# A change to a kernel

A Trainium2 kernel in Tile for eight cores. Each change is traced through the code before it is run; then its result is given, and at the end why.

## The inputs

From the reference program:

~~~python
kernel_name = 'mk_adaln_d1_jaxref_r8_c0a7a7'
~~~

The reference program's inputs, by name, type and shape, before any split over the cores:

~~~text
L0_attn_qkv: bfloat16 [4, 512, 256]
L0_attn_in_proj: bfloat16 [768, 256]
L0_attn_in_proj_bias: bfloat16 [768]
L0_attn_out_w: bfloat16 [256, 256]
L0_attn_out_b: bfloat16 [256]
L0_attn_alibi_slopes: bfloat16 [16]
L0_ffn_gate_w: bfloat16 [8, 256]
L0_ffn_w1: bfloat16 [704, 256]
L0_ffn_w3: bfloat16 [704, 256]
L0_ffn_w2: bfloat16 [256, 704]
L0_ffn_a1: bfloat16 [8, 16, 256]
L0_ffn_b1: bfloat16 [8, 704, 16]
L0_ffn_a3: bfloat16 [8, 16, 256]
L0_ffn_b3: bfloat16 [8, 704, 16]
L0_ffn_a2: bfloat16 [8, 16, 704]
L0_ffn_b2: bfloat16 [8, 256, 16]
L0_c: bfloat16 [4, 256]
L0_wmod: bfloat16 [256, 1536]
~~~

## The kernel

This version passes the check below.

~~~python
import ml_dtypes
import numpy as np
from concourse import bass, mybir
F = mybir.dt.float32
B = mybir.dt.bfloat16
U = mybir.dt.uint32
ALU = mybir.AluOpType
AF = mybir.ActivationFunctionType
NEG = -1.0e30
NEG2 = -1.0e18
SAFE = 1.0
AX = mybir.AxisListType
ET = mybir.EngineType
I = mybir.dt.int32
NWARM = 13
W1, W2, W4, W5, W6 = 2, 2, 2, 15, 8
def input_shard_spec():
    return {
        "L0_attn_qkv": (("core_a", "core_b"), None, None),
        "L0_c": (("core_a", "core_b"), None),
    }
def _bf(a):
    return np.ascontiguousarray(a).astype(ml_dtypes.bfloat16)
def _tables():
    i = np.arange(128)
    kq = np.zeros((2, 36, 768), np.float32)
    aug = np.zeros((36, 2, 16, 32), np.float32)
    order = ((0, 1, 3, 2), (1, 0, 2, 3))
    for h in range(2):
        kq[h, 0, :] = 1.0
        for s in range(4):
            kq[h, 32, s * 128 : s * 128 + 128] = 128 * order[h][s]
            kq[h, 33, s * 128 : s * 128 + 128] = i
            if s % 2 == 0:
                q0 = 512 + s * 64
                kq[h, 32, q0 : q0 + 128] = 128 * order[h][s]
                kq[h, 33, q0 : q0 + 128] = i
        kq[h, 34, 512:640] = 1.0
        kq[h, 35, 512:768] = 1.0
        if h == 0:
            kq[h, 34, 128:256] = NEG2
        else:
            kq[h, 35, 384:512] = NEG2
    aug[32, 0, :, 18] = -1.0
    aug[33, 0, :, 19] = -1.0
    aug[32, 1, :, 16] = 1.0
    aug[33, 1, :, 17] = 1.0
    aug[34, :, :, 20] = 1.0
    aug[35, :, :, 21] = 1.0
    eidx = np.broadcast_to((np.arange(128) // 16).astype(np.float32)[None, :], (128, 128))
    ones_eo = np.zeros((128, 2, 32), np.float32)
    ones_eo[:, 0, :16] = 1.0
    ones_eo[:, 1, 16:] = 1.0
    sel = np.zeros((128, 2, 128), np.float32)
    hi = np.float32(_bf(np.float32(1e-10)))
    for p in range(2):
        sel[16 * p :: 32, p, :] = hi
        sel[16 * p + 1 :: 32, p, :] = np.float32(1e-10) - hi
    tab = np.concatenate([eidx, ones_eo.reshape(128, 64), sel.reshape(128, 256)], axis=1)
    return _bf(kq), _bf(aug.reshape(36, 1024)), _bf(tab)
def kernel(tc, ins, outs):
    with tc.sbuf_pool(name="sb", bufs=1) as sb, tc.sbuf_pool(name="wk", bufs=2) as wk, tc.psum_pool(
        name="ps", bufs=1
    ) as ps:
        with tc.manual_schedule():
            _body(tc, ins, outs, sb, wk, ps)
def _body(tc, ins, outs, sb, wk, ps):
    nc = tc.nc
    out = outs[0]
    x = ins["L0_attn_qkv"]
    in_proj = ins["L0_attn_in_proj"]
    pbias = ins["L0_attn_in_proj_bias"]
    out_w = ins["L0_attn_out_w"]
    out_b = ins["L0_attn_out_b"]
    slopes = ins["L0_attn_alibi_slopes"]
    gate_w = ins["L0_ffn_gate_w"]
    w1, w3, w2 = ins["L0_ffn_w1"], ins["L0_ffn_w3"], ins["L0_ffn_w2"]
    a1, b1 = ins["L0_ffn_a1"], ins["L0_ffn_b1"]
    a3, b3 = ins["L0_ffn_a3"], ins["L0_ffn_b3"]
    a2, b2 = ins["L0_ffn_a2"], ins["L0_ffn_b2"]
    cin, wmod = ins["L0_c"], ins["L0_wmod"]
    kq_np, aug_np, tab_np = _tables()
    kq_d = nc.inline_tensor(kq_np, name="kq_tab")
    aug_d = nc.inline_tensor(aug_np, name="aug_tab")
    tab_d = nc.inline_tensor(tab_np, name="misc_tab")
    PE, ACT, DVE, POOL = nc.tensor, nc.scalar, nc.vector, nc.gpsimd
    nm = [0]
    slow = {}
    def b2t(shape, dt=F):
        if slow:
            slow["n"] = slow["n"] + 1
            v = slow["bufs"][slow["n"] % 2][:]
            if len(shape) == 3:
                return v.rearrange("p (a b) -> p a b", a=shape[1])
            if len(shape) == 4:
                return v.rearrange("p (a b c) -> p a b c", a=shape[1], b=shape[2])
            return v.rearrange("p (a b c d) -> p a b c d", a=shape[1], b=shape[2], c=shape[3])
        nm[0] += 1
        return ps.tile(shape, dt, name=f"pb{nm[0]}", tag="b2", bufs=3)
    def b1t(shape, dt=F):
        nm[0] += 1
        return ps.tile(shape, dt, name=f"pa{nm[0]}", tag="b1", bufs=2)
    def T(shape, name, dt=B):
        return sb.tile(shape, dt, name=name)
    def mm(o, lhsT, rhs, start, stop):
        PE.matmul(o, lhsT=lhsT, rhs=rhs, start=start, stop=stop, skip_group_check=True)
    xt = T([128, 4, 256], "xt")
    kq = T([128, 768], "kq")
    augt = T([128, 2, 16, 32], "augt")
    ipn = T([128, 6, 256], "ipn")
    wvT = T([128, 2, 256], "wvT")
    wp = T([128, 2, 2, 16, 32], "wp")
    vp = T([128, 4, 8, 96], "vp")
    zero = T([128, 512], "zero")
    epsc = T([128, 1], "epsc", F)
    lim = T([128, 2], "lim", F)
    POOL.memset(lim[:, 0:1], 1.0e-19)
    POOL.memset(lim[:, 1:2], 10.0)
    ident = T([128, 128], "ident")
    identf = T([128, 128], "identf", F)
    caus = T([128, 128], "caus")
    DVE.memset(zero[:], 0.0)
    DVE.memset(epsc[:], 1e-5)
    DVE.memset(wp[:], 0.0)
    DVE.memset(vp[:], 0.0)
    hh = nc.sync.partition_id() % 2
    xv = x[0].rearrange("(a i) d -> a i d", i=128)
    for s, tix in enumerate((hh, 1 - hh, 3 - hh, 2 + hh)):
        nc.sync.dma_start(out=xt[:, s], in_=xv[bass.ds(tix, 1)][0])
    ACT.dma_start(out=ipn[:], in_=in_proj.rearrange("(b p) d -> p b d", p=128))
    c_col = T([128, 2], "c_col")
    ACT.dma_start(out=c_col[:], in_=cin[0].rearrange("(k p) -> p k", p=128))
    wm = T([128, 2, 1536], "wm")
    wmv = wmod.rearrange("(k p) n -> p k n", p=128)
    ACT.preload_act_table_set("natural_log_exp_and_others")
    ACT.dma_start(out=wm[:, :, 0:512], in_=wmv[:, :, 0:512])
    POOL.affine_select(
        out=ident[:], in_=zero[:, 0:128], compare_op=ALU.not_equal, fill=1.0, base=0,
        pattern=[[-1, 128]], channel_multiplier=1,
    )
    POOL.memset(augt[:], 0.0)
    POOL.memset(kq[:], 0.0)
    POOL.dma_start(out=augt[0:36].rearrange("p a b c -> p (a b c)"), in_=aug_d[:, :])
    prow = T([1, 768], "prow")
    srow = T([1, 16], "srow")
    orow = T([1, 256], "orow")
    POOL.dma_start(out=prow[:], in_=pbias[None, :])
    POOL.dma_start(out=srow[:], in_=slopes[None, :])
    vb = T([128, 256], "vb")
    POOL.dma_start(out=vb[:], in_=pbias[None, 512:768].to_broadcast([128, 256]))
    nc.sync.dma_start(out=kq[0:36, :], in_=kq_d[bass.ds(hh, 1)][0])
    POOL.affine_select(
        out=caus[:], in_=zero[:, 0:128], compare_op=ALU.is_ge, fill=NEG, base=0,
        pattern=[[1, 128]], channel_multiplier=-1,
    )
    tab = T([128, 448], "tab")
    nc.sync.dma_start(out=tab[:], in_=tab_d[:, :])
    nc.sync.dma_start(out=wm[:, :, 512:1536], in_=wmv[:, :, 512:1536])
    bn_ = {}
    for nme, bt in (("b1", b1), ("b3", b3)):
        bn_[nme] = T([64, 8, 11, 16], nme + "n")
        nc.sync.dma_start(out=bn_[nme][:], in_=bt.rearrange("e (p c) r -> p e c r", c=11))
    b2n = T([64, 8, 4, 16], "b2n")
    nc.sync.dma_start(out=b2n[:], in_=b2.rearrange("e (p c) r -> p e c r", c=4))
    gwn = T([8, 256], "gwn")
    nc.sync.dma_start(out=orow[:], in_=out_b[None, :])
    nc.sync.dma_start(out=gwn[:], in_=gate_w[:, :])
    owT = T([128, 2, 256], "owT")
    w1T = T([128, 2, 704], "w1T")
    w3T = T([128, 2, 704], "w3T")
    a1T = T([128, 2, 128], "a1T")
    a3T = T([128, 2, 128], "a3T")
    w2T = T([128, 6, 256], "w2T")
    a2T = T([128, 6, 128], "a2T")
    FS = [min(f * 128, 576) for f in range(6)]
    for c in range(2):
        nc.sync.dma_start(out=owT[:, c, :], in_=out_w[:, c * 128 : (c + 1) * 128], transpose=True)
    for c in range(2):
        nc.sync.dma_start(out=w1T[:, c, :], in_=w1[:, c * 128 : (c + 1) * 128], transpose=True)
        nc.sync.dma_start(out=w3T[:, c, :], in_=w3[:, c * 128 : (c + 1) * 128], transpose=True)
    for c in range(2):
        for a, aT in ((a1, a1T), (a3, a3T)):
            nc.sync.dma_start(
                out=aT[:, c, :], in_=a.rearrange("e r d -> (e r) d")[:, c * 128 : (c + 1) * 128], transpose=True
            )
    for f, f0 in enumerate(FS):
        nc.sync.dma_start(out=w2T[:, f, :], in_=w2[:, f0 : f0 + 128], transpose=True)
        nc.sync.dma_start(
            out=a2T[:, f, :], in_=a2.rearrange("e r f -> (e r) f")[:, f0 : f0 + 128], transpose=True
        )
    av_ = augt[0:1].rearrange("p s (par a) x -> p s par a x", par=2)
    for s, c0 in ((0, 16), (1, 18)):
        for k in range(2):
            POOL.tensor_scalar(
                av_[:, s, :, :, c0 + k], srow[:].rearrange("p (a par) -> p par a", par=2), 4.0, None, ALU.mult
            )
    for s in range(2):
        POOL.tensor_copy(
            av_[:, s, :, :, 0:16],
            prow[:, s * 256 : s * 256 + 256].rearrange("p (a par d) -> p par a d", par=2, d=16),
        )
    def warm(n, w=512):
        wu = b2t([128, 512])
        for _ in range(n):
            mm(wu[:, 0:w], zero[:, 0:128], zero[:, 0:w], True, True)
    warm(NWARM)
    en = T([128, 2], "en", F)
    rs = T([128, 2], "rs", F)
    sc = T([128, 2], "sc")
    scb = T([128, 2, 128], "scb")
    st = T([128, 4, 6], "st", F)
    mv = T([128, 4, 2], "mv", F)
    lnv = T([128, 4], "lnv", F)
    rstd = T([128, 4], "rstd", F)
    xn = T([128, 4, 256], "xn")
    modc = T([128, 8], "modc", F)
    def mod_cols(dst0, m0):
        p = b1t([128, 4])
        for m in range(2):
            for c in range(2):
                for k in range(2):
                    o = (m0 + m) * 256 + c * 128
                    mm(p[:, m * 2 + c : m * 2 + c + 1], wm[:, k, o : o + 128], sc[:, k : k + 1], k == 0, k == 1)
        DVE.tensor_copy(modc[:, dst0 : dst0 + 2], p[:, 0:2])
        DVE.tensor_scalar(modc[:, dst0 + 2 : dst0 + 4], p[:, 2:4], 1.0, None, ALU.add)
    def stats(k):
        DVE.bn_stats(st[:, k, :], xt[:, k, :])
        DVE.bn_aggr(mv[:, k, :], st[:, k, :])
    def rstds(k0):
        ACT.activation(lnv[:, k0 : k0 + 2], mv[:, k0 : k0 + 2, 1], AF.Ln, bias=epsc[:])
        ACT.activation(rstd[:, k0 : k0 + 2], lnv[:, k0 : k0 + 2], AF.Exp, scale=-0.5)
    def xnorm(k):
        DVE.tensor_scalar(xn[:, k, :], xt[:, k, :], mv[:, k, 0:1], rstd[:, k : k + 1], ALU.subtract, ALU.mult)
    pw = b1t([128, 2, 512], B)
    for c in range(2):
        for b_ in range(4):
            PE.transpose(pw[:, c, b_ * 128 : b_ * 128 + 128], ipn[:, b_, c * 128 : c * 128 + 128], ident[:])
    pv = b1t([128, 2, 256], B)
    for c in range(2):
        for b_ in range(2):
            PE.transpose(pv[:, c, b_ * 128 : b_ * 128 + 128], ipn[:, 4 + b_, c * 128 : c * 128 + 128], ident[:])
    def wpcopy(eng, c, s_):
        eng(
            wp[:, c, s_].rearrange("p (par a) x -> p par a x", par=2)[:, :, :, 0:16],
            pw[:, c, s_ * 256 : s_ * 256 + 256].rearrange("p (a par d) -> p par a d", par=2, d=16),
        )
    ACT.activation(en[:], c_col[:], AF.Exp, scale=-1.0)
    stats(0)
    stats(1)
    rstds(0)
    DVE.tensor_scalar(en[:], en[:], 1.0, None, ALU.add)
    stats(2)
    DVE.reciprocal(rs[:], en[:])
    stats(3)
    rstds(2)
    DVE.tensor_tensor(out=sc[:], in0=rs[:], in1=c_col[:], op=ALU.mult)
    xnorm(0)
    xnorm(1)
    for s_ in (1, 0):
        wpcopy(ACT.copy, 0, s_)
        wpcopy(ACT.copy, 1, s_)
    xnorm(2)
    xnorm(3)
    ACT.copy(wvT[:], pv[:])
    kqT = T([128, 4, 768], "kqT")
    kT, qT = kqT[:, :, 0:512], kqT[:, :, 512:768]
    hT = T([128, 2, 512], "hT")
    hq = hT[:].rearrange("p c (t o i) -> p c t o i", t=2, o=2)
    GO = [0, 1, 2, 3]
    KQ = {}
    def kq_aug(g):
        KQ[g] = b2t([128, 2, 512])
        ws = slice(g * 4, g * 4 + 4)
        mm(KQ[g][:, 0], augt[:, 1, ws, :].rearrange("p a x -> p (a x)"), kq[:, 0:512], True, False)
        mm(KQ[g][:, 1, 0:256], augt[:, 0, ws, :].rearrange("p a x -> p (a x)"), kq[:, 512:768], True, False)
    for g in (0, 2, 1):
        kq_aug(g)
    mod_cols(0, 0)
    pT = [b1t([128, 512], B) for _ in range(2)]
    for k in range(4):
        for c in range(2):
            PE.transpose(pT[c][:, k * 128 : (k + 1) * 128], xn[:, k, c * 128 : (c + 1) * 128], ident[:])
    DVE.tensor_scalar(hT[:, 0, :], pT[0][:], modc[:, 2:3], modc[:, 0:1], ALU.mult, ALU.add)
    ACT.activation(hT[:, 1, :], pT[1][:], AF.Identity, scale=modc[:, 3:4], bias=modc[:, 1:2])
    def kqv(gi, g):
        ws = slice(g * 4, g * 4 + 4)
        p, p2 = KQ[g][:, 0], KQ[g][:, 1, 0:256]
        for c in range(2):
            mm(p, wp[:, c, 1, ws, :].rearrange("p a x -> p (a x)"), hT[:, c, :], False, c == 1)
        for c in range(2):
            mm(p2, wp[:, c, 0, ws, :].rearrange("p a x -> p (a x)"), hq[:, c, :, 0, :], False, c == 1)
        (ACT.copy if gi % 2 == 0 else DVE.tensor_copy)(
            kqT[:, g, :], KQ[g][:].rearrange("p a x -> p (a x)")[:, 0:768]
        )
    def vproj(t):
        p3 = b1t([128, 256])
        for c in range(2):
            mm(p3[:], hT[:, c, t * 128 : (t + 1) * 128], wvT[:, c, :], c == 0, c == 1)
        DVE.tensor_tensor(
            out=vp[:, t].rearrange("p a (two y) -> p a two y", y=48)[:, :, :, 0:16],
            in0=p3[:].rearrange("p (a two y) -> p a two y", two=2, y=16),
            in1=vb[:].rearrange("p (a two y) -> p a two y", two=2, y=16), op=ALU.add,
        )
    kqv(0, 0)
    kqv(1, 2)
    kq_aug(3)
    kqv(2, 1)
    kqv(3, 3)
    attT = T([128, 2, 256], "attT")
    hold = {}
    uid = [0]
    zsb = T([128, 2, 256], "zsb")
    def score(dst, u, e, par, kb, qs, start):
        G, jj = u
        j = 2 * jj + e
        mm(
            dst, kT[32 * j : 32 * j + 32, par * 2 + G, kb * 128 : (kb + 1) * 128],
            qT[32 * j : 32 * j + 32, par * 2 + G, qs], start, False,
        )
    def score_a(u, par):
        if par == 0:
            uid[0] += 1
            EA = wk.tile([128, 2, 2, 2, 256], B, name=f"EA{uid[0]}", tag="EA", bufs=3)
            EC = wk.tile([128, 2, 2, 2, 128], B, name=f"EC{uid[0]}", tag="EC", bufs=3)
            hold[u] = [EA, EC]
        A = b2t([128, 2, 2, 256])
        for kb in range(2):
            for e in range(2):
                score(A[:, e, kb, :], u, e, par, kb, slice(0, 256), kb == 0)
        for e in range(2):
            mm(A[:, e, 0, 0:128], ident[:], caus[:], False, True)
        if slow:
            for e in range(2):
                i = (par * 2 + u[0]) * 4 + 2 * u[1] + e
                for kb in range(2):
                    for t in range(2):
                        mm(A[:, e, kb, t * 128 : t * 128 + 128], slow["ones"][:], slow["dg"][:, t, i, :], False, True)
        ACT.activation(hold[u][0][:, par], A[:], AF.Exp, scale=0.25)
    def score_c(u):
        C = b2t([128, 2, 2, 2, 128])
        for par in range(2):
            for kb in range(2):
                for e in range(2):
                    score(C[:, e, par, kb, :], u, e, par, 2 + kb, slice(128, 256), par == 0 and kb == 0)
        for e in range(2):
            mm(C[:, e, :, 0, :], ident[:], caus[:].unsqueeze(1).to_broadcast([128, 2, 128]), False, True)
        if slow:
            for e in range(2):
                for par in range(2):
                    i = (par * 2 + u[0]) * 4 + 2 * u[1] + e
                    for kb in range(2):
                        mm(C[:, e, par, kb, :], slow["ones"][:], slow["dg"][:, 1, i, :], False, True)
        return C
    def exp_c(u, C):
        ACT.activation(hold[u][1][:], C[:], AF.Exp, scale=0.25)
    def zsum(u):
        G, jj = u
        EA, EC = hold[u]
        for par in range(2):
            for kb in range(4):
                for e in range(2):
                    r = slice(64 * jj + 32 * e, 64 * jj + 32 * e + 32)
                    rhs = EA[:, par, e, kb, :] if kb < 2 else EC[:, e, par, kb - 2, :]
                    mm(
                        ZS[r, G, slice(0, 256) if kb < 2 else slice(128, 256)],
                        tab[:, 128 + 32 * par : 160 + 32 * par], rhs, G == 0 and par == 0 and kb == 0, False,
                    )
                    yield
    def zcopy(u):
        G, jj = u
        r = slice(64 * jj, 64 * jj + 64)
        ACT.activation(zsb[r, G, :], ZS[r, G, :], AF.Copy, accum_out=acc[r, G : G + 1])
    def zbc(u):
        G, jj = u
        uid[0] += 1
        p = b2t([128, 2, 2, 256])
        for par in range(2):
            for e in range(2):
                r = slice(64 * jj + 32 * e, 64 * jj + 32 * e + 32)
                mm(p[:, e, par, :], tab[r, 192 + 128 * par : 320 + 128 * par], zsb[r, G, :], par == 0, par == 1)
        cc = wk.tile([128, 2, 2, 256], B, name=f"cc{uid[0]}", tag="cc")
        (ACT.copy if u == U4[3] else DVE.tensor_copy)(cc[:], p[:])
        EA, EC = hold[G, jj]
        XA = wk.tile([128, 2, 2, 2, 256], B, name=f"XA{uid[0]}", tag="XA")
        XC = wk.tile([128, 2, 2, 2, 128], B, name=f"XC{uid[0]}", tag="XC")
        for par in range(2):
            DVE.tensor_tensor(
                out=XA[:, par], in0=EA[:, par], in1=cc[:, :, par, :].unsqueeze(2).to_broadcast([128, 2, 2, 256]),
                op=ALU.max,
            )
            DVE.tensor_tensor(
                out=XC[:, :, par], in0=EC[:, :, par],
                in1=cc[:, :, par, 128:256].unsqueeze(2).to_broadcast([128, 2, 2, 128]), op=ALU.max,
            )
        hold[G, jj] += [XA, XC, cc]
    def avs(u):
        G, jj = u
        EA, EC, XA, XC, cc = hold.pop((G, jj))
        for par in range(2):
            blk = slice(32 * par, 32 * par + 32)
            for kb in range(5):
                for e in range(2):
                    j = 2 * jj + e
                    r = slice(32 * j, 32 * j + 32)
                    if kb == 4:
                        mm(AV[r, G, 0:128], v23[:, G * 4 + j, blk], cc[:, e, par, 0:128], False, par == 1)
                        yield
                        continue
                    rx = XA[:, par, e, kb, :] if kb < 2 else XC[:, e, par, kb - 2, :]
                    mm(
                        AV[r, G, slice(0, 256) if kb < 2 else slice(128, 256)], vp[:, kb, G * 4 + j, blk], rx,
                        G == 0 and par == 0 and kb == 0, False,
                    )
                    yield
    acc = T([128, 3], "acc", F)
    rzs = {}
    def recip(G):
        uid[0] += 1
        lz = wk.tile([128, 256], F, name=f"lz{uid[0]}", tag="lz")
        rz = wk.tile([128, 256], F, name=f"rz{uid[0]}", tag="rz")
        ACT.activation(lz[:], ZS[:, G, :], AF.Ln)
        ACT.activation(rz[:], lz[:], AF.Exp, scale=-1.0)
        rzs[G] = rz
    def norm(G):
        rz = rzs[G]
        DVE.tensor_tensor(out=attT[:, G, :], in0=AV[:, G, :], in1=rz[:], op=ALU.mult)
    def run(*gens):
        gens = list(gens)
        while gens:
            for g_ in list(gens):
                for _ in range(2):
                    if next(g_, 0) == 0:
                        gens.remove(g_)
                        break
    def low_layout(nme):
        bT[nme] = T([128, 704], nme + "T")
        p = b2t([128, 11, 64], B)
        for c in range(11):
            PE.transpose(p[:, c, :], bq[nme][:, c].rearrange("p e r -> p (e r)"), ident[0:64, 0:64])
        ACT.copy(bT[nme][:].rearrange("p (i c) -> p i c", c=11), p[:].rearrange("p c i -> p i c"))
    U4 = [(0, 0), (1, 0), (0, 1), (1, 1)]
    score_a(U4[0], 0)
    score_a(U4[0], 1)
    warm(W1)
    vproj(0)
    vproj(1)
    Cn = score_c(U4[0])
    exp_c(U4[0], Cn)
    warm(W2)
    vproj(2)
    vproj(3)
    bT = {}
    bq = {}
    for nme in ("b1", "b3"):
        bq[nme] = T([64, 11, 8, 16], nme + "q")
        POOL.tensor_copy(bq[nme][:], bn_[nme][:].rearrange("p e c r -> p c e r"))
    b2q = T([64, 4, 8, 16], "b2q")
    POOL.tensor_copy(b2q[:], b2n[:].rearrange("p e c r -> p c e r"))
    v23 = T([128, 8, 96], "v23")
    POOL.tensor_tensor(out=v23[:], in0=vp[:, 2], in1=vp[:, 3], op=ALU.add)
    DVE.tensor_copy(scb[:], sc[:].unsqueeze(2).to_broadcast([128, 2, 128]))
    score_a(U4[1], 0)
    DVE.tensor_copy(identf[:], ident[:])
    gg = T([128, 2, 256], "gg", F)
    gs = T([128, 2, 256], "gs", F)
    p = b1t([128, 2, 256])
    for n, m in ((0, 2), (1, 5)):
        for k in range(2):
            mm(p[:, n], scb[:, k, :], wm[:, k, m * 256 : m * 256 + 256], n == 0 and k == 0, n == 1 and k == 1)
    DVE.tensor_copy(gs[:], p[:])
    mod_cols(4, 3)
    sg = T([128, 2, 256], "sg", F)
    raw = T([128, 2, 256], "raw", F)
    POOL.tensor_scalar(sg[:], gs[:], 0.0, 0.5, ALU.is_ge, ALU.subtract)
    POOL.tensor_tensor(out=raw[:], in0=gs[:], in1=sg[:], op=ALU.mult)
    POOL.tensor_scalar(raw[:], raw[:], 0.125, 4.0, ALU.max, ALU.mult)
    POOL.tensor_tensor(out=gg[:], in0=sg[:], in1=raw[:], op=ALU.mult)
    owg = T([128, 2, 256], "owg")
    org = T([1, 256], "org")
    POOL.tensor_tensor(
        out=owg[:], in0=owT[:], in1=gg[:, 0:1, :].to_broadcast([128, 2, 256]), op=ALU.mult
    )
    POOL.tensor_tensor(out=org[:], in0=orow[:], in1=gg[0:1, 0, :], op=ALU.mult)
    POOL.memset(w2T[0:64, 5, :], 0.0)
    POOL.memset(a2T[0:64, 5, :], 0.0)
    ZS = b1t([128, 2, 256])
    AV = b1t([128, 2, 256])
    for n, u in enumerate(U4):
        nxt = U4[n + 1] if n < 3 else None
        if nxt:
            score_a(nxt, 1)
        if n >= 2:
            run(avs(U4[n - 2]), zsum(u))
        else:
            run(zsum(u))
        if nxt:
            Cn = score_c(nxt)
        zcopy(u)
        if nxt:
            exp_c(nxt, Cn)
        zbc(u)
        if n < 2:
            score_a(U4[n + 2], 0)
        if n == 3:
            low_layout("b1")
            low_layout("b3")
            run(avs(U4[2]))
            recip(0)
            recip(1)
            low_ = T([128, 512], "lowz")
            ACT.activation(low_[:], ZS[:].rearrange("p g q -> p (g q)"), AF.Exp, scale=-(2.0**61), accum_out=acc[:, 2:3])
            norm(0)
    b2r = T([128, 256], "b2r")
    gT = T([128, 2, 8], "gT", F)
    p = b2t([128, 272], B)
    for c in range(4):
        PE.transpose(p[:, c * 64 : c * 64 + 64], b2q[:, c].rearrange("p e r -> p (e r)"), ident[0:64, 0:64])
    for c in range(2):
        PE.transpose(p[:, 256 + 8 * c : 264 + 8 * c], gwn[:, c * 128 : (c + 1) * 128], ident[0:8, 0:8])
    ACT.copy(
        b2r[:].rearrange("p (i c) -> p i c", c=4), p[:, 0:256].rearrange("p (c i) -> p i c", c=4)
    )
    ACT.copy(gT[:], p[:, 256:272].rearrange("p (c e) -> p c e", c=2))
    w2g = T([128, 6, 256], "w2g")
    b2g = T([128, 256], "b2g")
    POOL.tensor_tensor(out=b2g[:], in0=b2r[:], in1=gg[:, 1, :], op=ALU.mult)
    POOL.tensor_tensor(
        out=w2g[:], in0=w2T[:], in1=gg[:, 1:2, :].to_broadcast([128, 6, 256]), op=ALU.mult
    )
    px = b2t([128, 2, 512])[:, :, 0:256]
    for t in range(2):
        mm(px[:, t], ident[:], xt[:, 2 * t, :], True, False)
        mm(px[:, t], kq[0:1, 0:128], org[:], False, False)
    fl = b2t([1, 1])
    for i in range(3):
        mm(fl[:], acc[:, i : i + 1], lim[:, i // 2 : i // 2 + 1], i == 0, i == 2)
    safe = T([1, 1], "safe", I)
    DVE.tensor_scalar(safe[:], fl[:], SAFE, None, ALU.is_le)
    ok = nc.values_load(safe[:], engines=(ET.PE, ET.Activation, ET.DVE), min_val=0, max_val=1)
    run(avs(U4[3]))
    norm(1)
    with tc.If(ok == 0, preferred_fallthrough_block=False):
        mxs = T([128, 2, 16], "mxs", F)
        dg = T([128, 2, 16, 128], "dg")
        ones = T([128, 128], "ones")
        DVE.memset(ones[:], 1.0)
        bufs2 = [b2t([128, 1024]) for _ in range(2)]
        slow.update(ones=ones, dg=dg, bufs=bufs2, n=0)
        for g in range(4):
            for j in range(4):
                Sq = b2t([128, 2, 512])
                r = slice(32 * j, 32 * j + 32)
                for t in range(2):
                    nk = 256 * (t + 1)
                    mm(Sq[:, t, 0:nk], qT[r, g, t * 128 : t * 128 + 128], kT[r, g, 0:nk], True, False)
                for t in range(2):
                    mm(Sq[:, t, t * 256 : t * 256 + 128], caus[:], ident[:], False, True)
                for t in range(2):
                    i = g * 4 + j
                    DVE.tensor_reduce(
                        out=mxs[:, t, i : i + 1], in_=Sq[:, t, 0 : 256 * (t + 1)], axis=AX.X, op=ALU.max
                    )
                    DVE.tensor_scalar(dg[:, t, i, :], ident[:], mxs[:, t, i : i + 1], -1.0, ALU.mult, ALU.mult)
        for u in U4:
            score_a(u, 0)
            score_a(u, 1)
            Cn = score_c(u)
            exp_c(u, Cn)
            run(zsum(u))
            zcopy(u)
            zbc(u)
            run(avs(u))
        for G in range(2):
            recip(G)
            norm(G)
    slow.clear()
    for t in range(2):
        mm(px[:, t], attT[:, 0, t * 128 : (t + 1) * 128], owg[:, 0, :], False, False)
    warm(W4, 256)
    x2 = T([128, 2, 256], "x2", F)
    st2 = T([128, 2, 6], "st2", F)
    mv2 = T([128, 2, 2], "mv2", F)
    lnv2 = T([128, 2], "lnv2", F)
    rstd2 = T([128, 2], "rstd2", F)
    xn2 = T([128, 2, 256], "xn2", F)
    for t in range(2):
        mm(px[:, t], attT[:, 1, t * 128 : (t + 1) * 128], owg[:, 1, :], False, True)
    warm(W5, 256)
    for t in range(2):
        DVE.bn_stats(st2[:, t, :], px[:, t])
        DVE.bn_aggr(mv2[:, t, :], st2[:, t, :])
        ACT.activation(lnv2[:, t : t + 1], mv2[:, t, 1:2], AF.Ln, bias=epsc[:])
        ACT.activation(rstd2[:, t : t + 1], lnv2[:, t : t + 1], AF.Exp, scale=-0.5)
    ACT.preload_act_table(AF.Silu)
    h2f = T([128, 2, 256], "h2f", F)
    h2T = T([128, 2, 256], "h2T")
    hp = [b1t([128, 256]) for _ in range(2)]
    for t in range(2):
        DVE.tensor_scalar(xn2[:, t, :], px[:, t], mv2[:, t, 0:1], rstd2[:, t : t + 1], ALU.subtract, ALU.mult)
        for c in range(2):
            PE.transpose(hp[c][:, t * 128 : (t + 1) * 128], xn2[:, t, c * 128 : (c + 1) * 128], identf[:])
    DVE.tensor_scalar(h2f[:, 0, :], hp[0][:], modc[:, 6:7], modc[:, 4:5], ALU.mult, ALU.add)
    ACT.activation(h2f[:, 1, :], hp[1][:], AF.Identity, scale=modc[:, 7:8], bias=modc[:, 5:6])
    DVE.tensor_copy(h2T[:, 0, :], h2f[:, 0, :])
    ACT.copy(h2T[:, 1, :], h2f[:, 1, :])
    warm(W6, 256)
    ACT.copy(x2[:], px)
    P = {}
    def base(f):
        P[f] = b2t([128, 2, 512])
        for n, wt_ in enumerate((w1T, w3T)):
            for c in range(2):
                mm(
                    P[f][:, n, :], wt_[:, c, FS[f] : FS[f] + 128],
                    h2T[:, c, :].unsqueeze(1).to_broadcast([128, 2, 256]), c == 0, False,
                )
    pg = b1t([128, 2, 8])
    for t in range(2):
        for c in range(2):
            mm(pg[:, t, :], h2f[:, c, t * 128 : (t + 1) * 128], gT[:, c, :], c == 0, c == 1)
    zp = b1t([128, 2, 256])
    for n, aT in enumerate((a1T, a3T)):
        for c in range(2):
            mm(zp[:, n, :], aT[:, c, :], h2T[:, c, :], c == 0, c == 1)
    base(0)
    lg = T([128, 2, 8], "lg", F)
    mx = T([128, 2, 8], "mx", F)
    ix = T([128, 2, 8], "ix", U)
    ixf = T([128, 2, 2], "ixf", F)
    oh = T([128, 2, 2, 128], "oh")
    MT = T([128, 2, 256], "MT")
    dd = T([128, 2], "dd", F)
    th = T([128, 2], "th", F)
    rw = T([128, 2, 2], "rw", F)
    for t in range(2):
        DVE.max(mx[:, t, :], pg[:, t, :])
        DVE.max_index(ix[:, t, :], mx[:, t, :], pg[:, t, :])
    DVE.tensor_copy(ixf[:], ix[:, :, 0:2])
    pm = b1t([128, 2, 2, 128], B)
    for s in range(2):
        for t in range(2):
            DVE.tensor_scalar(oh[:, s, t, :], tab[:, 0:128], ixf[:, t, s : s + 1], 2.0, ALU.is_equal, ALU.mult)
            PE.transpose(pm[:, s, t, :], oh[:, s, t, :], ident[:])
    DVE.tensor_copy(MT[:], pm[:].rearrange("p s t i -> p s (t i)"))
    base(1)
    base(2)
    zm = T([128, 2, 2, 256], "zm")
    for n in range(2):
        DVE.tensor_tensor(
            out=zm[:, n], in0=zp[:, n, :].unsqueeze(1).to_broadcast([128, 2, 256]), in1=MT[:], op=ALU.mult
        )
    DVE.tensor_tensor(out=dd[:], in0=mx[:, :, 1], in1=mx[:, :, 0], op=ALU.subtract)
    ACT.activation(th[:], dd[:], AF.Tanh, scale=0.5)
    DVE.tensor_scalar(rw[:, 1, :], th[:], 0.5, 0.5, ALU.mult, ALU.add)
    DVE.tensor_scalar(rw[:, 0, :], th[:], -0.5, 0.5, ALU.mult, ALU.add)
    act = T([128, 6, 512], "act")
    z2p = b1t([128, 512])
    def fin(f):
        p = P.pop(f)
        for n, nme in enumerate(("b1", "b3")):
            mm(p[:, n, :], bT[nme][:, FS[f] : FS[f] + 128], zm[:, n].rearrange("p s t -> p (s t)"), False, True)
        sl = wk.tile([128, 512], B, name=f"sl{f}", tag="sl")
        ACT.activation(sl[:], p[:, 0, :], AF.Silu)
        DVE.tensor_tensor(out=act[:, f, :], in0=p[:, 1, :], in1=sl[:], op=ALU.mult)
    def low(f):
        mm(z2p[:], a2T[:, f, :], act[:, f, :], f == 0, f == 5)
    for step in ("F0", "F1", "B3", "F2", "B4", "L0", "F3", "B5", "L1", "F4", "L2", "F5", "L3", "L4", "L5"):
        {"F": fin, "B": base, "L": low}[step[0]](int(step[1]))
    z2 = T([128, 512], "z2")
    DVE.tensor_tensor(out=z2[:], in0=z2p[:], in1=MT[:].rearrange("p s t -> p (s t)"), op=ALU.mult)
    ob = [T([128, 256], f"ob{t}") for t in range(2)]
    every = [T([128, 8, 256], f"every{t}") for t in range(2)]
    with tc.collective(replica_groups=[list(range(8))], shared_outs=[e_[:] for e_ in every], sems=2) as cc_:
        for t in range(2):
            prev = x2[:, t, :]
            for s_ in range(2):
                y = b1t([128, 256])
                v = slice(s_ * 256 + t * 128, s_ * 256 + t * 128 + 128)
                for f in range(6):
                    mm(y[:], act[:, f, v], w2g[:, f, :], f == 0, False)
                mm(y[:], z2[:, v], b2g[:], False, True)
                dst = wk.tile([128, 256], F, name=f"t1{t}", tag="t1") if s_ == 0 else ob[t]
                DVE.scalar_tensor_tensor(
                    out=dst[:], in0=y[:], scalar=rw[:, s_, t : t + 1], in1=prev, op0=ALU.mult, op1=ALU.add
                )
                prev = dst[:]
            cc_.remote_dma_broadcast_einops(every[t][:], ob[t][:], remote_sem=cc_.sems[t], repeat="R p f -> S p R f")
        for t in range(2):
            cc_.wait_inc(cc_.sems[t], 16, acquire=[every[t][:]])
            for b in range(4):
                (nc.sync if b % 2 == 0 else nc.scalar).dma_start(
                    out=out[b].rearrange("(a i) d -> i a d", i=128)[:, t * 2 : t * 2 + 2, :],
                    in_=every[t][:, 2 * b : 2 * b + 2, :] if t == 0 else every[t][:, 2 * b : 2 * b + 2, :][:, ::-1, :],
                )
~~~

## The check

Each version is built for the chip and then run in the instruction-level simulator with its race detector on. The run must end, and the outputs must be finite and agree with the reference within bounds. A version can fail by a data race, a semaphore race, a deadlock, NaN or inf, wrong values, a read of memory that it has not written, or a refusal by the build. The simulator fills memory that was never written with NaN and refuses most reads of bytes that still belong to an earlier tile. Tile gives a tile its slot at its first write; tiles of one tag take their slots in the order in which the code first writes them, while other ready work may be reordered; a deadlock over slots is found when the kernel is built.

## Change 1, to the kernel above

~~~diff
--- before.py
+++ after.py
@@ -13,6 +13,7 @@
 ET = mybir.EngineType
 I = mybir.dt.int32
 NWARM = 13
+HINT_AT = 3
 W1, W2, W4, W5, W6 = 2, 2, 2, 15, 8
 def input_shard_spec():
     return {
@@ -439,6 +440,7 @@
             PE.transpose(p[:, c, :], bq[nme][:, c].rearrange("p e r -> p (e r)"), ident[0:64, 0:64])
         ACT.copy(bT[nme][:].rearrange("p (i c) -> p i c", c=11), p[:].rearrange("p c i -> p i c"))
     U4 = [(0, 0), (1, 0), (0, 1), (1, 1)]
+    DISP = {e_: 0 for e_ in (ET.PE, ET.Activation, ET.DVE)}
     score_a(U4[0], 0)
     score_a(U4[0], 1)
     warm(W1)
@@ -498,17 +500,19 @@
         zcopy(u)
         if nxt:
             exp_c(nxt, Cn)
+        if n == HINT_AT:
+            tc.switch_hint(DISP, 2, label="smx")
         zbc(u)
         if n < 2:
             score_a(U4[n + 2], 0)
         if n == 3:
+            low_ = T([128, 512], "lowz")
+            ACT.activation(low_[:], ZS[:].rearrange("p g q -> p (g q)"), AF.Exp, scale=-(2.0**61), accum_out=acc[:, 2:3])
             low_layout("b1")
             low_layout("b3")
             run(avs(U4[2]))
             recip(0)
             recip(1)
-            low_ = T([128, 512], "lowz")
-            ACT.activation(low_[:], ZS[:].rearrange("p g q -> p (g q)"), AF.Exp, scale=-(2.0**61), accum_out=acc[:, 2:3])
             norm(0)
     b2r = T([128, 256], "b2r")
     gT = T([128, 2, 8], "gT", F)
@@ -535,14 +539,20 @@
     for i in range(3):
         mm(fl[:], acc[:, i : i + 1], lim[:, i // 2 : i // 2 + 1], i == 0, i == 2)
     safe = T([1, 1], "safe", I)
-    DVE.tensor_scalar(safe[:], fl[:], SAFE, None, ALU.is_le)
-    ok = nc.values_load(safe[:], engines=(ET.PE, ET.Activation, ET.DVE), min_val=0, max_val=1)
-    run(avs(U4[3]))
-    norm(1)
-    with tc.If(ok == 0, preferred_fallthrough_block=False):
-        mxs = T([128, 2, 16], "mxs", F)
-        dg = T([128, 2, 16, 128], "dg")
-        ones = T([128, 128], "ones")
+    DVE.tensor_scalar(safe[:], fl[:], SAFE, 0.0, ALU.is_le, ALU.is_equal)
+    bad = nc.values_load(safe[:], engines=(ET.PE, ET.Activation, ET.DVE), min_val=0, max_val=1)
+    x2 = T([128, 2, 256], "x2", F)
+    st2 = T([128, 2, 6], "st2", F)
+    mv2 = T([128, 2, 2], "mv2", F)
+    lnv2 = T([128, 2], "lnv2", F)
+    rstd2 = T([128, 2], "rstd2", F)
+    xn2 = T([128, 2, 256], "xn2", F)
+    h2f = T([128, 2, 256], "h2f", F)
+    h2T = T([128, 2, 256], "h2T")
+    mxs = T([128, 2, 16], "mxs", F)
+    dg = T([128, 2, 16, 128], "dg")
+    ones = T([128, 128], "ones")
+    def attention_exact():
         DVE.memset(ones[:], 1.0)
         bufs2 = [b2t([128, 1024]) for _ in range(2)]
         slow.update(ones=ones, dg=dg, bufs=bufs2, n=0)
@@ -573,38 +583,38 @@
         for G in range(2):
             recip(G)
             norm(G)
-    slow.clear()
-    for t in range(2):
-        mm(px[:, t], attT[:, 0, t * 128 : (t + 1) * 128], owg[:, 0, :], False, False)
-    warm(W4, 256)
-    x2 = T([128, 2, 256], "x2", F)
-    st2 = T([128, 2, 6], "st2", F)
-    mv2 = T([128, 2, 2], "mv2", F)
-    lnv2 = T([128, 2], "lnv2", F)
-    rstd2 = T([128, 2], "rstd2", F)
-    xn2 = T([128, 2, 256], "xn2", F)
-    for t in range(2):
-        mm(px[:, t], attT[:, 1, t * 128 : (t + 1) * 128], owg[:, 1, :], False, True)
-    warm(W5, 256)
-    for t in range(2):
-        DVE.bn_stats(st2[:, t, :], px[:, t])
-        DVE.bn_aggr(mv2[:, t, :], st2[:, t, :])
-        ACT.activation(lnv2[:, t : t + 1], mv2[:, t, 1:2], AF.Ln, bias=epsc[:])
-        ACT.activation(rstd2[:, t : t + 1], lnv2[:, t : t + 1], AF.Exp, scale=-0.5)
-    ACT.preload_act_table(AF.Silu)
-    h2f = T([128, 2, 256], "h2f", F)
-    h2T = T([128, 2, 256], "h2T")
-    hp = [b1t([128, 256]) for _ in range(2)]
-    for t in range(2):
-        DVE.tensor_scalar(xn2[:, t, :], px[:, t], mv2[:, t, 0:1], rstd2[:, t : t + 1], ALU.subtract, ALU.mult)
-        for c in range(2):
-            PE.transpose(hp[c][:, t * 128 : (t + 1) * 128], xn2[:, t, c * 128 : (c + 1) * 128], identf[:])
-    DVE.tensor_scalar(h2f[:, 0, :], hp[0][:], modc[:, 6:7], modc[:, 4:5], ALU.mult, ALU.add)
-    ACT.activation(h2f[:, 1, :], hp[1][:], AF.Identity, scale=modc[:, 7:8], bias=modc[:, 5:6])
-    DVE.tensor_copy(h2T[:, 0, :], h2f[:, 0, :])
-    ACT.copy(h2T[:, 1, :], h2f[:, 1, :])
-    warm(W6, 256)
-    ACT.copy(x2[:], px)
+        slow.clear()
+    def project():
+        for t in range(2):
+            mm(px[:, t], attT[:, 0, t * 128 : (t + 1) * 128], owg[:, 0, :], False, False)
+        warm(W4, 256)
+        for t in range(2):
+            mm(px[:, t], attT[:, 1, t * 128 : (t + 1) * 128], owg[:, 1, :], False, True)
+        warm(W5, 256)
+        for t in range(2):
+            DVE.bn_stats(st2[:, t, :], px[:, t])
+            DVE.bn_aggr(mv2[:, t, :], st2[:, t, :])
+            ACT.activation(lnv2[:, t : t + 1], mv2[:, t, 1:2], AF.Ln, bias=epsc[:])
+            ACT.activation(rstd2[:, t : t + 1], lnv2[:, t : t + 1], AF.Exp, scale=-0.5)
+        ACT.preload_act_table(AF.Silu)
+        hp = [ZS[:, 0, :], AV[:, 0, :]]
+        for t in range(2):
+            DVE.tensor_scalar(xn2[:, t, :], px[:, t], mv2[:, t, 0:1], rstd2[:, t : t + 1], ALU.subtract, ALU.mult)
+            for c in range(2):
+                PE.transpose(hp[c][:, t * 128 : (t + 1) * 128], xn2[:, t, c * 128 : (c + 1) * 128], identf[:])
+        DVE.tensor_scalar(h2f[:, 0, :], hp[0], modc[:, 6:7], modc[:, 4:5], ALU.mult, ALU.add)
+        ACT.activation(h2f[:, 1, :], hp[1], AF.Identity, scale=modc[:, 7:8], bias=modc[:, 5:6])
+        DVE.tensor_copy(h2T[:, 0, :], h2f[:, 0, :])
+        ACT.copy(h2T[:, 1, :], h2f[:, 1, :])
+        warm(W6, 256)
+        ACT.copy(x2[:], px)
+    for arm in tc.Switch({ET.PE: bad, ET.Activation: bad, ET.DVE: bad}, 2, hint="smx"):
+        if arm == 0:
+            run(avs(U4[3]))
+            norm(1)
+        else:
+            attention_exact()
+        project()
     P = {}
     def base(f):
         P[f] = b2t([128, 2, 512])
~~~

### Trace

1. The diff, hunk by hunk.
   - `HINT_AT = 3` is added, and `DISP` maps PE, Activation and DVE to 0.
   - At `n == 3`, `tc.switch_hint(DISP, 2, label="smx")` goes before `zbc(u)`.
   - `low_` and its `AF.Exp` over ZS, with `acc[:, 2:3]`, move ahead of `low_layout`.
   - The safe flag is inverted and loaded as `bad`.
   - `x2`, `st2`, `mv2`, `lnv2`, `rstd2`, `xn2`, `h2f`, `h2T`, `mxs`, `dg` and `ones` are named before the branch.
   - The `tc.If` body becomes `attention_exact()`, and the output projection with the second norm becomes `project()`.
   - `hp` becomes views of ZS and AV in place of two new b1 tiles.
   - A two-arm `tc.Switch` runs `avs(U4[3])` and `norm(1)` in arm 0, `attention_exact()` in arm 1, and `project()` in both.

2. Polarity of the flag. `DVE.tensor_scalar(safe[:], fl[:], SAFE, 0.0, ALU.is_le, ALU.is_equal)` gives (fl <= 1) == 0. With fl = 0.3 the first op gives 1 and the second 0, so arm 0, the fast one. With fl = 5 it gives 0 then 1, so arm 1. A NaN compares false and also gives 1. Only 0 and 1 reach the int32 tile, within `max_val=1`. The input is one PSUM operand on the Vector engine and both scalars are immediates, which is legal.

3. Moved `low_`. Is ZS complete at its new place? At n = 3, `run(avs(U4[2-1]), zsum(u))` has issued the last of the four zsum groups, and `zcopy(u)` already reads ZS after them. `zbc` writes a b2 tile and not ZS. The later `recip(0)` and `recip(1)` only read ZS. Column 2 of `acc` is read by the `fl` matmuls much later, and columns 0 and 1 come from `zcopy`. The value is the same as before and the tile is still written once.

4. Engines in the arms. The switch names PE, Activation and DVE. Arm 0 has matmuls, a DVE multiply in `norm`, and the `project` lines on PE, DVE and ACT. Arm 1 has `DVE.memset`, `DVE.tensor_reduce`, `DVE.tensor_scalar`, matmuls, activations and the copies of `zbc`. No POOL or sync instruction stands in either arm, and `bad` is loaded on exactly these three engines. This closes the question of an engine that does not branch.

5. PSUM slots. b2 has 3 slots of 4 KiB, 6 banks; b1 has 2 slots of one bank. At the switch `px` holds one b2 slot, and `fl` is done once `safe` is written. Two b2 slots are free.
   - Arm 0: the three `warm` calls in `project` each take one `wu`, used only by PE and given back in the arm. Two slots are enough.
   - Arm 1: `bufs2` takes both free slots. Every further `b2t` until `slow.clear()` returns one of these two, and `Sq` alternates between them. Their last use is the last `zbc` copy. `slow.clear()` now ends `attention_exact()`, so `project()` takes real tiles for `wu` from the slots that `bufs2` gives back.
   The `px` slot is needed until `ACT.copy(x2[:], px)` in either arm, and `base(0)` follows the switch.

6. b1 slots. ZS and AV hold both. Could a b1 tile be wanted inside an arm while they are still live there? `hp = [ZS[:, 0, :], AV[:, 0, :]]` takes none, and nothing else in the arms calls `b1t`. `pg` and `zp` come after the switch, when both are released. No slot cycle arises.

7. wk slots in arm 1, taking the cautious case that tiles read only in arm 0 keep their slots through the switch. XA, XC and cc have 2 slots; U4[2]'s are free after `run(avs(U4[2]))`, U4[3]'s may stay held. One free slot is left. Arm 1 runs `zbc(u)` then `run(avs(u))` for each u, so each XA is finished before the next is written: trip 1 uses the slot, trip 2 reuses it, and so to trip 4. EA and EC have 3 slots and their U4[3] tiles are last read in `zbc`, before the switch. `rz` has 2: `rzs[1]` may hold one, and arm 1 does `recip(G)` then `norm(G)`, so one slot serves. Everything fits even on that reading.

8. `hold` in Python. Arm 0 is traced first and pops U4[3]. Arm 1 then calls `score_a(u, 0)`, which stores a fresh `[EA, EC]` for each u before `zbc` extends it and `avs` pops five entries. No key is missing.

9. ZS and AV as transpose targets. Does a transpose overwrite something still needed? In arm 0, `norm(1)` reads `AV[:, 1, :]` before `project`, and ZS was last read by `recip` and `low_`. Writes to `AV[:, 0, :]` share AV's bank, and the Tile notes say same-bank pairs of two engines within a tensor are serialized, so the PE write waits for the DVE read. The projection matmuls also depend on `attT[:, 1]`, then stats, then `xn2`, which puts that read far earlier anyway. In arm 1 the last readers are `recip(1)` and `norm(1)`, on the same chain. The fp32 transposes have fp32 output of 256 columns, 1 KiB. The Trainium skill's PSUM page says a `first_mm` write clears bits and not data; each 128-column transpose writes its own columns without accumulation, so the first half keeps its data. DVE reads hp[0] in ZS's bank and ACT reads hp[1] in AV's: different banks.

10. Accumulation in arm 1 without `avs(U4[3])`. AV at that point holds partial sums. `avs((0,0))` starts with `start` for G == 0, par 0, kb 0 on quadrants 0 and 1, and (0,1) does so on quadrants 2 and 3. These clear the bits of the whole bank there, so G = 1 overwrites at its first writes. ZS follows the same rule. `px` got its start on each of its two banks before the switch and gets only `start=False` in whichever arm runs.

11. Written bytes after the switch. `x2`, `h2f`, `h2T` are written in `project()`, which both arms call, so either path writes them before `base`, `pg` and the final add. Both halves of `attT` are written on both paths: `norm(0)` before plus `norm(1)` in arm 0, both in arm 1. `mxs`, `dg` and `ones` are written only in arm 1 and read only there. Names are unique and one buffer each, as before, so SBUF does not grow.

12. Hint and activation table. The hint carries predicted arms and a label matching `hint="smx"`, two arms on both sides; it touches no tile. Each arm ends with `preload_act_table(AF.Silu)`, so the state at the join agrees; arm 1 begins with Exp and Ln, whose loads the Trainium skill's activation-table page says are placed per block. The builder's rules for these switch calls are not among the printed lines.

13. Weighing. No certain fault appears. The riskiest new access is the transposes into ZS and AV while those banks carry attention sums; the tracked accesses and the `attT` to `px` to `xn2` chain close it. What remains is the unprinted handling of semaphores and releases across arms. The forecast is that the version passes.

Verdict before the run: it passes the check (chance of passing: 79 in 100).

### Result

The version passed the check.

## Why change 1 passed

A near version deadlocked:

~~~text
concourse.bass_interp.DeadlockException: Deadlock detected!
Tile pa44_830 (needed by I-833, InstMatmult from kernel.py::604) is waiting for a slot of tag 'b1' of pool 'ps' (bufs=2); all of that tag's slots are held by pa23_426, pa24_427.
If the tiles on a line above must be live at the same time, raise bufs= for their tag or give some of them another tag.
Core 0, ins I-834, InstMatmult from kernel.py::604 deadlocked waiting for instruction I-833, InstMatmult from kernel.py::604 to start in instruction I-834
Core 0, ins I-836, InstMatmult from kernel.py::604 deadlocked waiting for instruction I-833, InstMatmult from kernel.py::604 to start in instruction I-836
[cut]
~~~

From that version to this one:

~~~diff
--- before.py
+++ after.py
@@ -598,11 +598,11 @@
             ACT.activation(rstd2[:, t : t + 1], lnv2[:, t : t + 1], AF.Exp, scale=-0.5)
         ACT.preload_act_table(AF.Silu)
-        hp = [b1t([128, 256]) for _ in range(2)]
+        hp = [ZS[:, 0, :], AV[:, 0, :]]
         for t in range(2):
             DVE.tensor_scalar(xn2[:, t, :], px[:, t], mv2[:, t, 0:1], rstd2[:, t : t + 1], ALU.subtract, ALU.mult)
             for c in range(2):
                 PE.transpose(hp[c][:, t * 128 : (t + 1) * 128], xn2[:, t, c * 128 : (c + 1) * 128], identf[:])
-        DVE.tensor_scalar(h2f[:, 0, :], hp[0][:], modc[:, 6:7], modc[:, 4:5], ALU.mult, ALU.add)
-        ACT.activation(h2f[:, 1, :], hp[1][:], AF.Identity, scale=modc[:, 7:8], bias=modc[:, 5:6])
+        DVE.tensor_scalar(h2f[:, 0, :], hp[0], modc[:, 6:7], modc[:, 4:5], ALU.mult, ALU.add)
+        ACT.activation(h2f[:, 1, :], hp[1], AF.Identity, scale=modc[:, 7:8], bias=modc[:, 5:6])
         DVE.tensor_copy(h2T[:, 0, :], h2f[:, 0, :])
         ACT.copy(h2T[:, 1, :], h2f[:, 1, :])
~~~

The place most likely to break is the scratch for the transposes inside the switch. Tag `b1` has `bufs=2`, and `ZS` and `AV` occupy both slots. Arm 0's attention code still uses `AV`, through `run(avs(U4[3]))` and `norm(1)`, and `attention_exact()` uses both, through `run(zsum(u))`, `run(avs(u))`, `recip(G)` and `norm(G)`. The passing version takes no new slot: `hp = [ZS[:, 0, :], AV[:, 0, :]]`.

The near version wrote `hp = [b1t([128, 256]) for _ in range(2)]` at that line. Its message says tile pa44_830 waits for a slot of tag `b1`, "all of that tag's slots are held by pa23_426, pa24_427"; counting the increments of `nm` in code order, `ZS` is pa23, `AV` is pa24, and pa44 is `hp[0]` of arm 0. The waiting instruction is an InstMatmult, fitting that arm's first `PE.transpose`. In that version arm 0 does not use `ZS` at all, and its last use of `AV` is `norm(1)`, before the transposes; yet both slots are still held there. Both tiles are still used in arm 1, and their slots do not come back before `hp` wants them in arm 0. In the kernel before the change the same `b1t` line stood after the `tc.If`, where both tiles were finished.

The reuse is sound on data: the transposes depend on `xn2`, hence `px`, hence both halves of `attT`, whose `norm` reads `AV` and the reciprocal of `ZS`. The deciding rule, slots held by live tiles, comes from the code and the message.

On a chip. No chip run of this version is shown, and a pass in the simulator leaves that open.

The trace in hindsight. The forecast was right. Step 6 decided it: "`hp = [ZS[:, 0, :], AV[:, 0, :]]` takes none" is exactly the line that differs from the deadlocked version, and step 9 checked the overwrite.

False steps. Step 3: "the last of the four zsum groups" is placed in `run(avs(U4[2-1]), zsum(u))`, which at n = 3 is `avs(U4[1])`; this holds. Step 8: "Arm 0 is traced first and pops U4[3]" holds for `arm == 0`. Step 5's two free b2 slots recount as 3 less `px`. 

The pass settles, for the build and for the path that was simulated, the doubts in steps 7, 12 and 13 on releases, the hint and the join, which rested on unprinted builder rules. The result does not show which arm was taken, so it does not show that both arms were executed.

To carry over. When code that allocates PSUM tiles is moved into the arms of a switch, list which tiles of the same tag are still used in any arm, and check that the arm needs no slot they hold until the join.
